# A change to a kernel

A Trainium2 kernel in raw Bass. Each change is traced through the code before it is run; then its result is given, and at the end why.

## The kernel

This version passes the check below. Parts that the changes do not touch are left out, as marked.

~~~python
from contextlib import ExitStack
import concourse.bass as bass
from concourse import mybir
F32 = mybir.dt.float32
BF16 = mybir.dt.bfloat16
ALU = mybir.AluOpType
ACT = mybir.ActivationFunctionType
AX = mybir.AxisListType.X
P = 128
EPS = 1e-5
MASK_WEIGHT = 1000000.0
def decoder_layer(nc, x, ctx_in, mask, attn_w, attn_b, cross_w, cross_b, Wg, W1, b1, W2, b2, out):
    B, T, C = x.shape
# ... lines 14 to 16 left out
    CT = C // P
    NT = B * T // P
    TB = T // P
    E, _, HID = W1.shape
    HT = HID // P
    G = 4
    NG = H // G
    BLOCKS = B * NG
    HALF = 512
    UNITS = BLOCKS * (T // HALF)
    QT = HALF // P
    STACK = 6 * DH
    SCALE = float(DH) ** -0.5
    BLOCK_COLS = G * T
    with ExitStack() as scope:
        def sb(name, shape, dt=F32):
            return scope.enter_context(nc.sbuf_tensor(name, shape, dt))
        def sem(name):
            return scope.enter_context(nc.semaphore(name))
        def dram(name, shape, dt):
            return nc.dram_tensor(name, shape, dt).ap()
# ... lines 38 to 45 stand in the diff
        big_f = big[:].bitcast(F32)
# ... lines 47 to 54 stand in the diff
        bias_col = sb("bias_col", [P, 4, CT])
        bias_row = sb("bias_row", [P, 2, C])
        o_sb = sb("o_sb", [P, HALF])
        alpha = sb("alpha", [P, 8])
        stat = sb("stat", [P, 2, G * QT])
        mparts = sb("mparts", [P, 2, P // (G * QT), G * QT], BF16)
        minus_one = sb("minus_one", [P, G * QT])
        mres = sb("mres", [P, 2, G * QT])
        m_rows = sb("m_rows", [P, 2, P], BF16)
        rsum = sb("rsum", [P, QT, G])
        head_mask = sb("head_mask", [P, P // DH])
# ... lines 66 to 71 stand in the diff
        split = y_flat[:, 1024:4096].bitcast(BF16).rearrange("p (s j q) -> p s j q", s=4, j=3)
# ... lines 73 to 80 stand in the diff
            pos[0] += n
            return big_f[:, pos[0] - n:pos[0]]
        w1_sb = carve(E * CT * HID).rearrange("p (e a h) -> p e a h", e=E, a=CT)
        q2t = carve(CT * B * T).rearrange("p (a t) -> p a t", a=CT)
        pt = carve(H * HALF).rearrange("p (h q) -> p h q", h=H)
# ... lines 86 to 97 left out
        yt = carve(2 * C).rearrange("p (s a q) -> p s a q", s=2, a=CT)
        assert pos[0] <= big_f.shape[1]
        pos[0] = E * CT * HID
        SLOT_TILES = (2 * B * T + E * (P - 1)) // P
        w2_sb = carve(E * HT * C).rearrange("p (e a c) -> p e a c", e=E, a=HT)
# ... lines 103 to 112 stand in the diff
        ones = carve(P)
        many = carve(E * 48).rearrange("p (a b) -> p a b", b=48)
# ... lines 115 to 129 stand in the diff
        s_sign, s_bin = sem("s_sign"), sem("s_bin")
        s_ones = sem("s_ones")
        t_ready, t_evac = sem("t_ready"), sem("t_evac")
        qk_ready, hi_done, r_done, mid_done, lo_done = (sem(n) for n in ("qk_ready", "hi_done", "r_done", "mid_done", "lo_done"))
        part_stored = [sem(f"part_stored{i}") for i in range(4)]
        vp_ready, v_evac = sem("vp_ready"), sem("v_evac")
        v_stored = [sem(f"v_stored{i}") for i in range(2)]
        stack_loaded = sem("stack_loaded")
        v_loaded = [sem(f"v_loaded{i}") for i in range(2)]
        st_ready, exp_done, pv_done, o_copied = sem("st_ready"), sem("exp_done"), sem("pv_done"), sem("o_copied")
        sm_ready, sm_free, dve_own = sem("sm_ready"), sem("sm_free"), sem("dve_own")
        pool_own, parts_done = sem("pool_own"), sem("parts_done")
        rows_stored = sem("rows_stored")
        rows_loaded = [sem(f"rows_loaded{i}") for i in range(2)]
        x_biased = sem("x_biased")
        yt_ready, yt_evac, pj_ready, added, ln_done, xt_ready, xt_evac = (
            sem(n) for n in ("yt_ready", "yt_evac", "pj_ready", "added", "ln_done", "xt_ready", "xt_evac"))
        ld_ctx, c_ready, c_evac, kv_done = sem("ld_ctx"), sem("c_ready"), sem("c_evac"), sem("kv_done")
        q2_ready, q2_evac = sem("q2_ready"), sem("q2_evac")
        s2_ready, sc_done, mx_done, sub_done, exp2_done, ptr_ready, ptr_evac = (
            sem(n) for n in ("s2_ready", "sc_done", "mx_done", "sub_done", "exp2_done", "ptr_ready", "ptr_evac"))
# ... lines 151 to 157 stand in the diff
        xs_t, xst_evac, up_ready, hid_done, hid_tr, relu_done, down_ready, y_biased = (
# ... lines 159 to 165 stand in the diff
        SM_UNIT = G * QT + 2
        SM_FIRST = 2 * G * QT
# ... lines 168 to 185 left out
        def _(sp):
# ... lines 187 to 208 left out
            def load_stacks(n):
                for m, stack, parts in ((0, q_stack, (0, 0, 0, 1, 1, 2)), (1, k_stack, (0, 1, 2, 0, 1, 0))):
# ... lines 211 to 221 stand in the diff
                if b == 0:
                    for s in range(4):
                        sp.wait_ge(part_stored[s], 32)
                    load_stacks(0)
                for j in range(4 * b, 4 * b + 4):
# ... lines 227 to 233 stand in the diff
                sp.dma_start(v_ring[:, q], v_heads[bass.ds(n, 1)].rearrange("o (k p) c -> p (o k) c", p=P)
                             ).then_inc(v_loaded[q], 16)
            def move_rows(n, q, u, pos_=MT_POS):
# ... lines 237 to 239 left out
                dst = q_stack[STACK:STACK + 3, bass.ds(n * BLOCK_COLS, BLOCK_COLS)].rearrange("p (h t) -> p h t", h=G)
# ... lines 241 to 271 left out
            for i, b in enumerate((cross_b[2], cross_b[3])):
                sp.dma_start(bias2_row[:, i, :], b.rearrange("(o c) -> o c", o=1).broadcast_to([P, C])).then_inc(ld_ctx, 16)
# ... lines 274 to 277 left out
            sp.dma_start(wg_sb, Wg.rearrange("(a p) e -> p a e", p=P)).then_inc(ld_wg, 16)
            sp.dma_start(b1_rows, b1.rearrange("(o e) h -> o (e h)", o=1).broadcast_to([P, E * HID])).then_inc(ld_w2, 16)
# ... lines 280 to 301 stand in the diff
            sp.wait_ge(out_stored, 16 * NT)
        @block.gpsimd
        def _(pool):
            own = [0]
            def link(ins):
# ... lines 307 to 314 stand in the diff
            pool.wait_ge(s_ident, 1)
            nc.gpsimd.tensor_copy(ident_b[:], ident[:]).then_inc(s_identb, 1)
            link(nc.gpsimd.memset(head_mask[:], SCALE))
            link(nc.gpsimd.affine_select(out=head_mask[:], in_=head_mask[:], compare_op=ALU.is_ge, fill=0.0, base=0,
                                         pattern=[[-DH, P // DH]], channel_multiplier=1))
            nc.gpsimd.affine_select(out=head_mask[:], in_=head_mask[:], compare_op=ALU.is_ge, fill=0.0, base=DH - 1,
# ... lines 321 to 326 stand in the diff
            pool.wait_ge(ld_bias, 6 * 16)
            for t in range(NT):
                nc.gpsimd.tensor_tensor(x_sb[:, t, :], x_sb[:, t, :], bias_row[:, 1, :], ALU.add).then_inc(x_biased, 1)
            def shifts(q, u, rounds, mt_done=None):
                pool.wait_ge(sm_free, mt_done)
                base = own[0]
                m, a, r = stat[:, q], mparts[:, q], mres[:, q]
                nc.gpsimd.tensor_tensor(a[:, 0], m, minus_one[:], ALU.mult).then_inc(pool_own, 1)
                pool.wait_ge(pool_own, rounds + 1)
                nc.gpsimd.tensor_tensor(r, m, a[:, 0], ALU.add).then_inc(pool_own, 1)
# ... lines 337 to 358 left out
            for t in range(NT):
                pool.wait_ge(xt_ready, t + 1)
                nc.gpsimd.tensor_tensor(x_sb[:, t, :], x_sb[:, t, :], bias2_row[:, 1, :], ALU.add).then_inc(x_biased, 1)
            for j in range(2 * NT):
                pool.wait_ge(mx_done, j + 1)
                nc.gpsimd.tensor_tensor(sc[:, j % 4], sc[:, j % 4],
                                        mx2[:, j % 4, :].unsqueeze(2).broadcast_to([P, HB, S2]), ALU.subtract).then_inc(sub_done, 1)
            pool.wait_ge(y2_done, 4 * NG)
            link(nc.gpsimd.iota(upto_i, [[1, 48]], base=0, channel_multiplier=0))
            nc.gpsimd.tensor_copy(upto, upto_i).then_inc(s_upto, 1)
# ... lines 369 to 391 stand in the diff
            nc.scalar.activation(w_bin[:, :, :, :], w_raw[:, 0:4], ACT.Sign).then_inc(s_sign, 1)
            act.wait_ge(ld_bias, 6 * 16)
            for k in range(16):
                act.wait_ge(t_ready, k + 1)
                if k < 8:
                    a, g = k // 4, k % 4
                    dst = xt[:, a, 512 * g:512 * (g + 1)]
                    src = psum[:, k % 4, :]
                else:
                    m = (k - 8 + 4) % 8
                    dst = wt[:, m]
                    src = psum[:, k % 4, :].rearrange("p (a o) -> p a o", a=CT)
# ... lines 404 to 407 left out
            for j in range(16):
# ... lines 409 to 412 left out
                nc.scalar.activation(split[:, j % 4, 0], psum[:, 4 + j % 4, :], ACT.Identity,
                                     bias=bias_col[:, m, a:a + 1]).then_inc(hi_done, 1)
# ... lines 415 to 420 left out
            def exps(n, q, first=False, pos_=OT_POS):
                u = n * 2 + q
                for kt in range(TB):
                    for h in range(G):
# ... lines 425 to 428 left out
                        nc.scalar.activation(probs[:, kt % 2 * G + h, :], psum[:, ST_BANK + i % 3, :], ACT.Exp,
                                             scale=SCALE).then_inc(exp_done, 1)
# ... lines 431 to 439 left out
            exps(BLOCKS - 1, 0)
            exps(BLOCKS - 1, 1, pos_=0)
            act.wait_ge(sm_ready, sm_index(UNITS - 2, 2, False) + 1)
            copy_o(UNITS - 1)
# ... lines 444 to 463 stand in the diff
            for a in range(CT):
                act.wait_ge(c_ready, 2 + a)
                nc.scalar.activation(k2t[:, a], psum[:, 7 if a else 6, 0:B * S2].rearrange("p (b k) -> p b k", b=B),
                                     ACT.Identity, bias=bias_col[:, 3, a:a + 1]).then_inc(c_evac, 1)
            for j in range(8):
                a, ch = j // 4, j % 4
                act.wait_ge(q2_ready, j + 1)
                nc.scalar.activation(q2t[:, a, 512 * ch:512 * (ch + 1)], psum[:, j % 4, :], ACT.Identity,
                                     bias=bias_col[:, 2, a:a + 1]).then_inc(q2_evac, 1)
# ... lines 473 to 517 left out
            with act.Fori(1, (SLOT_TILES - 3) // 2) as m:
                xst_copy(m * 2 + 2, 0)
                relu(m * 2 + 1, 1)
                xst_copy(m * 2 + 3, 1)
                relu(m * 2 + 2, 0)
# ... lines 523 to 530 stand in the diff
            def link(ins):
                own[0] += 1
                ins.then_inc(dve_own, 1)
                dve.wait_ge(dve_own, own[0])
# ... lines 535 to 576 left out
            def shift_row(q, k, slot):
                dve.wait_ge(sm_ready, k + 1)
                rows = psum[0:3 * G * QT, 2 * slot, :].bitcast(BF16)[:, 0:P]
                nc.vector.tensor_copy(m_rows[0:3 * G * QT, q], rows).then_inc(sm_free, 1)
            def normalise(n, q, k, slot, own_value):
# ... lines 582 to 585 left out
                dst = y[:, q * QT:(q + 1) * QT, bass.ds(n, 1), :]
# ... lines 587 to 617 left out
            normalise(BLOCKS - 1, 1, k0 + 3, 1, start + UNITS - 1)
            own[0] = start + UNITS
            def norm_stats(t, k):
                if k >= 4:
# ... lines 622 to 634 stand in the diff
                        dve.wait_ge(x_biased, k + 1)
# ... lines 636 to 644 stand in the diff
                    dve.wait_ge(c_evac, 2 + a)
                    nc.vector.tensor_tensor(k2bd[:, b, a].rearrange("p (h k) -> p h k", h=HB),
                                            k2t[:, a, b].unsqueeze(1).broadcast_to([P, HB, S2]),
                                            head_mask[:].unsqueeze(2).broadcast_to([P, HB, S2]), ALU.mult).then_inc(kv_done, 1)
            dve.wait_ge(ld_ctx, 16 * (B + 3))
            for b in range(B):
                dve.wait_ge(c_ready, 2 + CT + b)
                nc.vector.tensor_tensor(v2[0:S2, b, :, 0:DH], psum[0:S2, 4 + b, 0:C].rearrange("p (h d) -> p h d", h=H),
                                        bias2_row[0:S2, 0, :].rearrange("p (h d) -> p h d", h=H), ALU.add).then_inc(kv_done, 1)
# ... lines 654 to 666 left out
            def cross_norm(c):
                for g in range(NG):
# ... lines 669 to 675 left out
                    nc.vector.tensor_tensor(y[:, half * QT:(half + 1) * QT, b * NG + g, :].rearrange("p t (h d) -> p t h d", h=G),
                                            o[:, :, :, 0:DH], rsum[:].unsqueeze(3).broadcast_to([P, QT, G, DH]), ALU.mult).then_inc(y2_done, 1)
            for j in range(2 * NT + LAG):
                if j < 2 * NT:
# ... lines 680 to 753 stand in the diff
                if not (isinstance(i, int) and i < 2):
                    dve.wait_ge(ys_stored[s], ys_turn(i, s))
# ... lines 756 to 762 stand in the diff
            down_bias(0, 0)
            up_bias(2, 0)
            down_bias(1, 1)
            with dve.Fori(1, (SLOT_TILES - 1) // 2) as m:
                up_bias(m * 2 + 1, 1)
                down_bias(m * 2, 0)
# ... lines 769 to 784 stand in the diff
            pe.wait_ge(s_identb, 1)
            for k in range(16):
# ... lines 787 to 793 left out
                else:
# ... lines 795 to 798 left out
                    src = w_bin[:, m] if m < 4 else w_raw[:, m]
# ... lines 800 to 834 left out
            def shift_tile(q, k, slot, parts):
                pe.wait_ge(parts_done, parts)
                pe.wait_ge(sm_free, k - 1)
                dst = psum[:, 2 * slot, :].bitcast(BF16)[:, 0:P]
# ... lines 839 to 912 left out
            def project(stage):
                base, m = stage * NT, 3 + 4 * stage
                if stage == 0:
                    pe.wait_ge(sm_free, k0 + 4)
# ... lines 917 to 945 stand in the diff
                for b in range(B):
                    mm = pe.transpose(psum[:, 6, (a * B + b) * S2:(a * B + b + 1) * S2], ctx_sb[0:S2, b, a * P:(a + 1) * P], ident[0:S2, 0:S2])
# ... lines 948 to 1012 left out
            for j in range(2 * NT + LAG):
                if j < 2 * NT:
                    cross_s(j)
                if j >= LAG:
                    cross_t(j - LAG)
# ... lines 1018 to 1035 stand in the diff
                    pe.wait_ge(xst_evac, i - 1)
                for a in range(CT):
                    mm = pe.transpose(psum[:, 6 + s, a * P:(a + 1) * P], xs_in[:, s, a * P:(a + 1) * P], ident[:])
                mm.then_inc(xs_t, 1)
# ... lines 1040 to 1105 left out
~~~

## The check

Each version is built for the chip and then run in the instruction-level simulator with its race detector on. The run must end, and the outputs must be finite and agree with the reference within bounds. A version can fail by a data race, a semaphore race, a deadlock, NaN or inf, wrong values, a read of memory that it has not written, or a refusal by the build. The simulator fills memory that was never written with NaN and refuses most reads of bytes that still belong to an earlier tile.

## Change 1, to the kernel above

~~~diff
--- before.py
+++ after.py
@@ -38,8 +38,9 @@
         qk_parts = dram("qk_parts", (2, 3, B, C, T), BF16)
         v_heads = dram("v_heads", (BLOCKS, T, G * 32), F32)
         shift_rows = dram("shift_rows", (2, 3 * G * QT, P), BF16)
-        x_sorted = dram("x_sorted", ((2 * B * T + E * (P - 1)) // P, P, C), F32)
-        y_sorted = dram("y_sorted", ((2 * B * T + E * (P - 1)) // P, P, C), F32)
+        ROOM = B * T + P
+        x_sorted = dram("x_sorted", (E * ROOM, C + 2), F32)
+        y_token = dram("y_token", (2 * B * T + E * P, C), F32)
         big = sb("big", [P, 2 * BLOCKS * BLOCK_COLS], BF16)
         q_stack = big[:, 0:BLOCKS * BLOCK_COLS]
         k_stack = big[:, BLOCKS * BLOCK_COLS:]
@@ -47,8 +48,10 @@
         xt = sb("xt", [P, CT, B * T])
         probs = xt[:].rearrange("p a t -> p (a t)").rearrange("p (s q) -> p s q", q=HALF)
         v_ring = sb("v_ring", [P, 2, T // P, G * 32])
+        number = sb("number", [P, NT], mybir.dt.int32)
         y = sb("y", [P, TB, BLOCKS, G * DH])
-        x_sb = sb("x_sb", [P, NT, C])
+        x_ext = sb("x_ext", [P, NT, C + 2])
+        x_sb = x_ext[:, :, 0:C]
         wt = sb("wt", [P, 8, CT, C])
         ident = sb("ident", [P, P])
         ident_b = sb("ident_b", [P, P], BF16)
@@ -66,6 +69,8 @@
         bn = sb("bn", [P, 4, 6])
         mv = sb("mv", [P, 4, 2])
         std = sb("std", [P, 4])
+        waited = sb("waited", [P, 2])
+        shift = sb("shift", [P, 4])
         y_flat = y[:].rearrange("p t n c -> p (t n c)")
         w_raw = y_flat.rearrange("p (m a c) -> p m a c", m=8, a=CT)
         resid = y_flat[:, 0:1024].rearrange("p (s q) -> p s q", s=2)
@@ -73,8 +78,6 @@
         v_flat = v_ring[:].rearrange("p s k c -> p (s k c)")
         w_bin = v_flat.rearrange("p (m a c) -> p m a c", m=4, a=CT)
         v_stage = v_flat.rearrange("p (s k h d) -> p s k h d", s=2, k=2, h=H)
-        zeros = q_stack[:, (BLOCKS - 1) * BLOCK_COLS:].bitcast(F32)
-        ZERO_STORES = -(-((2 * B * T + E * (P - 1)) // P) // 8)
         psum = scope.enter_context(nc.psum_tensor("psum", [P, 8, 512], F32))
         pos = [0]
         def carve(n):
@@ -103,10 +106,11 @@
         b1_rows = carve(E * HID)
         b2_rows = carve(E * C)
         wg_sb = carve(CT * E).rearrange("p (a e) -> p a e", a=CT)
-        route = carve(10 * NT * E).rearrange("p (n t e) -> p n t e", n=10, t=NT)
-        prob, prob2, first, second, chosen, before, scan_a, scan_b, weigh, counts = (route[:, i] for i in range(10))
+        route = carve(8 * NT * E).rearrange("p (n t e) -> p n t e", n=8, t=NT)
+        prob, others, first, second, chosen, before, weigh, logits = (route[:, i] for i in range(8))
         rows = carve(10 * NT).rearrange("p (n t) -> p n t", n=10)
-        row_a, top1, top2, share1, share2, place1, place2, row_b, row_c, row_d = (rows[:, i] for i in range(10))
+        row_a, top1, top2, share1, share2, place1, place2, best, row_b, row_c = (rows[:, i] for i in range(10))
+        upto_row = carve((NT + 1) * E).rearrange("p (t e) -> p t e", e=E)
         upto = carve(48)
         upto_i = carve(48).bitcast(mybir.dt.int32)
         earlier = carve(P)
@@ -115,15 +119,29 @@
         e_rows = carve(4 * E).rearrange("p (n e) -> p n e", n=4)
         tile_e = carve(48)
         tile_expert = carve(48).bitcast(mybir.dt.int32)
+        tile_row = carve(48)
+        tile_place = carve(48).bitcast(mybir.dt.int32)
+        real = carve(48)
+        fill_row = carve(E).bitcast(mybir.dt.int32)
+        fill = carve(E * (C + 2)).rearrange("p (e c) -> p e c", e=E)
+        fill_id = carve(E).bitcast(mybir.dt.int32)
+        of_two = carve(2)
+        dest = carve(2).bitcast(mybir.dt.uint32)
         places = carve(2 * NT).bitcast(mybir.dt.uint32).rearrange("p (k t) -> p k t", k=2)
-        xs_in = carve(2 * C).rearrange("p (s c) -> p s c", s=2)
-        xst = carve(2 * C).rearrange("p (s a q) -> p s a q", s=2, a=CT)
-        hid = carve(2 * HID).rearrange("p (s h) -> p s h", s=2)
-        hid_t = carve(2 * HID).rearrange("p (s a q) -> p s a q", s=2, a=HT)
-        y_out = carve(2 * C).rearrange("p (s c) -> p s c", s=2)
         assert pos[0] <= YT_AT
-        pos[0] = E * CT * HID + 8 * C
-        gathered = big_f[:, E * CT * HID:E * CT * HID + 8 * C].rearrange("p (s k c) -> p s k c", s=4, k=2)
+        xt_flat = xt[:].rearrange("p a t -> p (a t)")
+        pos[0] = 0
+        def carve_xt(n):
+            pos[0] += n
+            return xt_flat[:, pos[0] - n:pos[0]]
+        xs_in = carve_xt(2 * (C + 2)).rearrange("p (s c) -> p s c", s=2)
+        xst = carve_xt(2 * C).rearrange("p (s a q) -> p s a q", s=2, a=CT)
+        hid = carve_xt(2 * HID).rearrange("p (s h) -> p s h", s=2)
+        hid_t = carve_xt(2 * HID).rearrange("p (s a q) -> p s a q", s=2, a=HT)
+        y_out = carve_xt(2 * C).rearrange("p (s c) -> p s c", s=2)
+        assert pos[0] <= CT * B * T
+        gathered = big_f[:, 0:2 * NT * C].rearrange("p (k t c) -> p t k c", k=2, t=NT)
+        assert 2 * NT * C <= E * CT * HID
         s_ident, s_identb = sem("s_ident"), sem("s_identb")
         s_hm = sem("s_hm")
         ld_x, ld_w, ld_bias = sem("ld_x"), sem("ld_w"), sem("ld_bias")
@@ -151,7 +169,8 @@
         pv2_ready, o2_copied, ot_ready, y2_done = (sem(n) for n in ("pv2_ready", "o2_copied", "ot_ready", "y2_done"))
         mask_scaled, v2_ones = sem("mask_scaled"), sem("v2_ones")
         ld_w1, ld_w2, ld_wg = sem("ld_w1"), sem("ld_w2"), sem("ld_wg")
-        zeros_set, zeros_stored, s_upto, s_tri = (sem(n) for n in ("zeros_set", "zeros_stored", "s_upto", "s_tri"))
+        s_upto, s_tri, s_fill, fill_known, fill_stored, tiles_known = (
+            sem(n) for n in ("s_upto", "s_tri", "s_fill", "fill_known", "fill_stored", "tiles_known"))
         lg_ready, lg_sub, lg_exp, mask_ready, ranks_ready, placed, scattered = (
             sem(n) for n in ("lg_ready", "lg_sub", "lg_exp", "mask_ready", "ranks_ready", "placed", "scattered"))
         xs_loaded = [sem(f"xs_loaded{i}") for i in range(2)]
@@ -159,7 +178,8 @@
             sem(n) for n in ("xs_t", "xst_evac", "up_ready", "hid_done", "hid_tr", "relu_done", "down_ready", "y_biased"))
         ys_stored = [sem(f"ys_stored{i}") for i in range(2)]
         got = [sem(f"got{i}") for i in range(4)]
-        mixed = sem("mixed")
+        mixed, scaled, first_added, rstd_ready, dest_done, compared = (
+            sem(n) for n in ("mixed", "scaled", "first_added", "rstd_ready", "dest_done", "compared"))
         out_stored, stats_done, sqrt_done = sem("out_stored"), sem("stats_done"), sem("sqrt_done")
         x_tok = x.rearrange("b (t p) c -> p (b t) c", p=P)
         out_tok = out.rearrange("b (t p) c -> p (b t) c", p=P)
@@ -211,11 +231,6 @@
                     for j, part in enumerate(parts):
                         sp.dma_start(stack_block(stack[DH * j:DH * (j + 1)], n).rearrange("d (h t) -> d h t", h=G),
                                      by_block[m, part, bass.ds(n, 1)].rearrange("o d h t -> (o d) h t")).then_inc(stack_loaded, 16)
-            sp.wait_ge(zeros_set, 1)
-            for i in range(0, SLOT_TILES, 8):
-                k = min(8, SLOT_TILES - i)
-                sp.dma_start(x_sorted[i:i + k].rearrange("k p c -> p k c"),
-                             zeros[:, 0:k * C].rearrange("p (k c) -> p k c", k=k)).then_inc(zeros_stored, 16)
             for b in range(B):
                 for j in range(8 * b, 8 * b + 8):
                     store_parts(j)
@@ -227,7 +242,6 @@
                     store_v(j)
             for s in range(4):
                 sp.wait_ge(part_stored[s], 64)
-            sp.wait_ge(zeros_stored, 16 * ZERO_STORES)
             sp.wait_ge(stack_loaded, STACK_LOADS)
             load_stacks(1)
             def load_v(n, q):
@@ -280,22 +294,34 @@
             for e in range(E):
                 sp.dma_start(w2_sb[:, e], W2[e].rearrange("(a p) c -> p a c", p=P)).then_inc(ld_w2, 16)
             sp.dma_start(b2_rows, b2.rearrange("(o e) c -> o (e c)", o=1).broadcast_to([P, E * C])).then_inc(ld_w2, 16)
+            sp.wait_ge(s_fill, 1)
+            sp.wait_ge(fill_known, 1)
+            for e in range(E):
+                row = sp.value_load(fill_row[0:1, e:e + 1], min_val=e * ROOM, max_val=e * ROOM + B * T)
+                sp.dma_start(x_sorted[bass.ds(row, P)], fill[:, e]).then_inc(fill_stored, 16)
+            sp.wait_ge(tiles_known, 1)
             sp.wait_ge(scattered, 2 * NT * 16)
-            for i in range(2):
-                sp.dma_start(xs_in[:, i], x_sorted[i]).then_inc(xs_loaded[i], 16)
-            def expert_io(i, s, load=True):
-                if load:
-                    sp.wait_ge(xs_t, i + 1)
-                    sp.dma_start(xs_in[:, s], x_sorted[bass.ds(i + 2, 1)].rearrange("o p c -> p (o c)")).then_inc(xs_loaded[s], 16)
-                if not (isinstance(i, int) and i == 0):
-                    sp.wait_ge(y_biased, i)
-                    sp.dma_start(y_sorted[bass.ds(i - 1, 1)].rearrange("o p c -> p (o c)"), y_out[:, 1 - s]).then_inc(ys_stored[1 - s], 16)
-            expert_io(0, 0)
+            sp.wait_ge(fill_stored, E * 16)
+            def load_tile(i, s):
+                place = sp.value_load(tile_place[0:1, bass.ds(i, 1)], min_val=0, max_val=E * ROOM // P - 1)
+                sp.dma_start(xs_in[:, s], x_sorted.rearrange("(n p) c -> n p c", p=P)[bass.ds(place, 1)].rearrange("o p c -> p (o c)")
+                             ).then_inc(xs_loaded[s], 16)
+            load_tile(0, 0)
+            load_tile(1, 1)
+            def next_tile(i, s):
+                sp.wait_ge(xs_t, i + 1)
+                sp.wait_ge(dest_done, i + 1)
+                load_tile(i + 2, s)
+            next_tile(0, 0)
             with sp.Fori(0, (SLOT_TILES - 3) // 2) as m:
-                expert_io(m * 2 + 1, 1)
-                expert_io(m * 2 + 2, 0)
-            for i in range(SLOT_TILES - 2, SLOT_TILES + 1):
-                expert_io(i, i % 2, load=False)
+                next_tile(m * 2 + 1, 1)
+                next_tile(m * 2 + 2, 0)
+            for s in range(2):
+                sp.wait_ge(ys_stored[s], 16 * ((SLOT_TILES + 1 - s) // 2))
+            by_choice = y_token[0:2 * B * T].rearrange("(k t p) c -> k p t c", k=2, p=P)
+            for g in range(4):
+                for k in range(2):
+                    sp.dma_start(gathered[:, 4 * g:4 * g + 4, k], by_choice[k, :, 4 * g:4 * g + 4]).then_inc(got[g], 16)
             for g in range(NT):
                 sp.wait_ge(ln_done, 2 * NT + g + 1)
                 sp.dma_start(out_tok[:, g:g + 1, :], x_sb[:, g:g + 1, :]).then_inc(out_stored, 16)
@@ -307,8 +333,6 @@
                 own[0] += 1
                 ins.then_inc(pool_own, 1)
                 pool.wait_ge(pool_own, own[0])
-            nc.gpsimd.memset(zeros, 0.0).then_inc(zeros_set, 1)
-            pool.wait_ge(zeros_set, 1)
             link(nc.gpsimd.memset(ident[:], 0.0))
             nc.gpsimd.affine_select(out=ident[:], in_=ident[:], compare_op=ALU.not_equal, fill=1.0, base=0,
                                     pattern=[[-1, P]], channel_multiplier=1).then_inc(s_ident, 1)
@@ -321,6 +345,8 @@
                                     pattern=[[DH, P // DH]], channel_multiplier=-1).then_inc(s_hm, 1)
             link(nc.gpsimd.memset(minus_one[:], -1.0))
             link(nc.gpsimd.memset(mparts[:], 0.0))
+            link(nc.gpsimd.iota(number[:], [[P, NT]], base=B * T, channel_multiplier=1))
+            link(nc.gpsimd.tensor_copy(x_ext[:, :, C], number[:]))
             nc.gpsimd.memset(k_stack[STACK:STACK + 3, :], 1.0).then_inc(s_ones, 1)
             pool.wait_ge(s_ones, 1)
             pool.wait_ge(t_ready, 8)
@@ -369,23 +395,31 @@
             link(nc.gpsimd.memset(ones, 1.0))
             nc.gpsimd.affine_select(out=earlier, in_=ones, compare_op=ALU.is_ge, fill=0.0, base=-1,
                                     pattern=[[1, P]], channel_multiplier=-1).then_inc(s_tri, 1)
-            pool.wait_ge(placed, 1)
-            pool.wait_ge(zeros_stored, 16 * ZERO_STORES)
-            pool.wait_ge(ln_done, 2 * NT)
+            link(nc.gpsimd.memset(fill, 0.0))
+            link(nc.gpsimd.iota(fill_id, [[P, E]], base=2 * B * T, channel_multiplier=1))
+            link(nc.gpsimd.tensor_copy(fill[:, :, C], fill_id))
+            nc.gpsimd.memset(fill[:, :, C + 1], -1.0).then_inc(s_fill, 1)
+            for g in range(NT // 4):
+                pool.wait_ge(placed, g + 1)
+                for t in range(4 * g, 4 * g + 4):
+                    for k in range(2):
+                        pool.indirect_dma_start(out=x_sorted[:, :],
+                                                out_offset=bass.IndirectOffsetOnAxis(ap=places[:, k, t:t + 1], axis=0),
+                                                in_=x_ext[:, t, :], in_offset=None).then_inc(scattered, 16)
+            def store_results(i, s):
+                pool.wait_ge(y_biased, i + 1)
+                if not (isinstance(i, int) and i == 0):
+                    pool.wait_ge(ys_stored[1 - s], (i + (1 - s)) * 8)
+                nc.gpsimd.tensor_tensor(waited[:, s:s + 1], minus_one[:, 0:1], minus_one[:, 0:1], ALU.add)
+                pool.indirect_dma_start(out=y_token[:, :], out_offset=bass.IndirectOffsetOnAxis(ap=dest[:, s:s + 1], axis=0),
+                                        in_=y_out[:, s], in_offset=None).then_inc(ys_stored[s], 16)
+            store_results(0, 0)
+            with pool.Fori(0, (SLOT_TILES - 1) // 2) as m:
+                store_results(m * 2 + 1, 1)
+                store_results(m * 2 + 2, 0)
             for t in range(NT):
-                for k in range(2):
-                    pool.indirect_dma_start(out=x_sorted.rearrange("n p c -> (n p) c"),
-                                            out_offset=bass.IndirectOffsetOnAxis(ap=places[:, k, t:t + 1], axis=0),
-                                            in_=x_sb[:, t, :], in_offset=None).then_inc(scattered, 16)
-            for s in range(2):
-                pool.wait_ge(ys_stored[s], 16 * ((SLOT_TILES + 1 - s) // 2))
-            for t in range(NT):
-                if t >= 4:
-                    pool.wait_ge(mixed, 2 * (t - 3))
-                for k in range(2):
-                    pool.indirect_dma_start(out=gathered[:, t % 4, k], out_offset=None,
-                                            in_=y_sorted.rearrange("n p c -> (n p) c"),
-                                            in_offset=bass.IndirectOffsetOnAxis(ap=places[:, k, t:t + 1], axis=0)).then_inc(got[t % 4], 16)
+                pool.wait_ge(scaled, t + 1)
+                nc.gpsimd.tensor_tensor(x_sb[:, t, :], x_sb[:, t, :], gathered[:, t, 0], ALU.add).then_inc(first_added, 1)
         @block.scalar
         def _(act):
             act.wait_ge(ld_w, 16 * 8)
@@ -444,20 +478,26 @@
             def norm_sqrt(k):
                 act.wait_ge(stats_done, k + 1)
                 nc.scalar.activation(std[:, k % 4:k % 4 + 1], mv[:, k % 4, 1:2], ACT.Sqrt, bias=EPS).then_inc(sqrt_done, 1)
+            def norm_apply(t, k):
+                act.wait_ge(rstd_ready, k + 1)
+                nc.scalar.activation(x_sb[:, t, :], x_sb[:, t, :], ACT.Identity, bias=shift[:, k % 4:k % 4 + 1],
+                                     scale=std[:, k % 4:k % 4 + 1]).then_inc(ln_done, 1)
             def proj_copies(stage):
                 base = stage * NT
-                for t in range(NT + 2):
+                for t in range(NT + 5):
                     if t < NT:
                         act.wait_ge(yt_ready, base + t + 1)
                         if base + t >= 2:
                             act.wait_ge(pj_ready, base + t - 1)
                         nc.scalar.copy(yt[:, t % 2], psum[:, t % 2, 0:C].rearrange("p (a q) -> p a q", a=CT)).then_inc(yt_evac, 1)
-                    if 1 <= t <= NT:
-                        norm_sqrt(base + t - 1)
-                    if t >= 2:
-                        act.wait_ge(xt_ready, base + t - 1)
-                        nc.scalar.copy(xt[:, :, (t - 2) * P:(t - 1) * P],
-                                       psum[:, 4 + t % 2, 0:C].rearrange("p (a q) -> p a q", a=CT)).then_inc(xt_evac, 1)
+                    if 2 <= t < NT + 2:
+                        norm_sqrt(base + t - 2)
+                    if 3 <= t < NT + 3:
+                        norm_apply(t - 3, base + t - 3)
+                    if t >= 5:
+                        act.wait_ge(xt_ready, base + t - 4)
+                        nc.scalar.copy(xt[:, :, (t - 5) * P:(t - 4) * P],
+                                       psum[:, 4 + (t - 5) % 2, 0:C].rearrange("p (a q) -> p a q", a=CT)).then_inc(xt_evac, 1)
             proj_copies(0)
             act.wait_ge(c_ready, 1)
             nc.scalar.copy(ctx_t[:, :, :, :], psum[:, 6, 0:CT * B * S2].rearrange("p (a b k) -> p a b k", a=CT, b=B)).then_inc(c_evac, 1)
@@ -523,8 +563,14 @@
             xst_copy(SLOT_TILES - 1, (SLOT_TILES - 1) % 2)
             relu(SLOT_TILES - 2, SLOT_TILES % 2)
             relu(SLOT_TILES - 1, (SLOT_TILES - 1) % 2)
-            for t in range(NT):
-                norm_sqrt(2 * NT + t)
+            for t in range(NT + 3):
+                if t < NT:
+                    act.wait_ge(got[t // 4], 32)
+                    nc.scalar.activation(gathered[:, t, 0], gathered[:, t, 0], ACT.Identity, scale=share1[:, t:t + 1]).then_inc(scaled, 1)
+                if 2 <= t < NT + 2:
+                    norm_sqrt(2 * NT + t - 2)
+                if t >= 3:
+                    norm_apply(t - 3, 2 * NT + t - 3)
         @block.vector
         def _(dve):
             own = [0]
@@ -622,13 +668,13 @@
                     dve.wait_ge(ln_done, k - 3)
                 link(nc.vector.bn_stats(bn[:, k % 4], x_sb[:, t, :]))
                 nc.vector.bn_aggr(mv[:, k % 4], bn[:, k % 4]).then_inc(stats_done, 1)
-            def norm_apply(t, k):
+            def norm_post(k):
                 dve.wait_ge(sqrt_done, k + 1)
                 link(nc.vector.reciprocal(std[:, k % 4:k % 4 + 1], std[:, k % 4:k % 4 + 1]))
-                nc.vector.tensor_scalar(x_sb[:, t, :], x_sb[:, t, :], mv[:, k % 4, 0:1], std[:, k % 4:k % 4 + 1],
-                                        ALU.subtract, ALU.mult).then_inc(ln_done, 1)
-            def residual(stage):
-                for t in range(NT + 1):
+                nc.vector.scalar_tensor_tensor(out=shift[:, k % 4:k % 4 + 1], in0=mv[:, k % 4, 0:1], scalar=-1.0,
+                                               in1=std[:, k % 4:k % 4 + 1], op0=ALU.mult, op1=ALU.mult).then_inc(rstd_ready, 1)
+            def residual(stage, last_step, also=None):
+                for t in range(last_step + 1):
                     k = stage * NT + t
                     if t < NT:
                         dve.wait_ge(pj_ready, k + 1)
@@ -636,9 +682,11 @@
                         nc.vector.tensor_tensor(x_sb[:, t, :], x_sb[:, t, :], psum[:, 2 + t % 2, 0:C], ALU.add).then_inc(added, 1)
                         dve.wait_ge(added, k + 1)
                         norm_stats(t, k)
-                    if t >= 1:
-                        norm_apply(t - 1, k - 1)
-            residual(0)
+                    if 2 <= t < NT + 2:
+                        norm_post(k - 2)
+                    if also is not None:
+                        also(t)
+            residual(0, NT + 1)
             dve.wait_ge(s_hm, 1)
             for b in range(B):
                 for a in range(CT):
@@ -680,74 +728,98 @@
                     cross_scores(j)
                 if j >= LAG and (j - LAG) % 8 == 7:
                     cross_norm((j - LAG) // 8)
-            residual(1)
-            dve.wait_ge(lg_ready, 1)
-            dve.wait_ge(s_upto, 1)
-            lg = psum[:, 6, 0:NT * E].rearrange("p (t e) -> p t e", e=E)
+            number_of = e_rows[:, 0].unsqueeze(1)
             def bc(v, n=E):
                 return v.unsqueeze(2).broadcast_to([P, v.shape[1], n])
-            link(nc.vector.tensor_scalar(e_rows[:, 0], upto[:, 0:E], -1.0, float(E), ALU.mult, ALU.add))
-            rank = e_rows[:, 0].unsqueeze(1).broadcast_to([P, NT, E])
-            link(nc.vector.reduce_max(row_a, lg, AX))
-            nc.vector.tensor_tensor(prob, lg, bc(row_a), ALU.subtract).then_inc(lg_sub, 1)
+            def choose(g):
+                ts = slice(4 * g, 4 * g + 4)
+                if g == 0:
+                    dve.wait_ge(s_upto, 1)
+                    link(nc.vector.tensor_scalar(e_rows[:, 0], upto[:, 0:E], -1.0, float(E), ALU.mult, ALU.add))
+                    link(nc.vector.tensor_scalar(upto_row[:, 0], upto[:, 0:E], float(ROOM), None, ALU.mult))
+                dve.wait_ge(lg_ready, 4 * g + 4)
+                link(nc.vector.tensor_copy(logits[:, ts], psum[:, 6 + g % 2, 0:4 * E].rearrange("p (t e) -> p t e", e=E)))
+                for values_, one, top in ((logits, first, best), (others, second, row_b)):
+                    link(nc.vector.reduce_max(top[:, ts], values_[:, ts], AX))
+                    link(nc.vector.tensor_tensor(one[:, ts], values_[:, ts], bc(top[:, ts]), ALU.is_equal))
+                    link(nc.vector.tensor_tensor(one[:, ts], one[:, ts], number_of.broadcast_to([P, 4, E]), ALU.mult))
+                    link(nc.vector.reduce_max(row_a[:, ts], one[:, ts], AX))
+                    link(nc.vector.tensor_tensor(one[:, ts], one[:, ts], bc(row_a[:, ts]), ALU.is_equal))
+                    if one is first:
+                        link(nc.vector.tensor_scalar(x_ext[:, ts, C + 1], row_a[:, ts], -1.0, float(E), ALU.mult, ALU.add))
+                        link(nc.vector.scalar_tensor_tensor(out=others[:, ts], in0=one[:, ts], scalar=-3e38, in1=values_[:, ts],
+                                                            op0=ALU.mult, op1=ALU.add))
+                nc.vector.tensor_tensor(chosen[:, ts], first[:, ts], second[:, ts], ALU.add).then_inc(mask_ready, 1)
+            def place(g):
+                ts = slice(4 * g, 4 * g + 4)
+                dve.wait_ge(ranks_ready, g + 1)
+                for t in range(4 * g, 4 * g + 4):
+                    link(nc.vector.tensor_tensor(upto_row[:, t + 1], upto_row[:, t],
+                                                 psum[:, 6 + g % 2, (8 + t % 4) * E:(9 + t % 4) * E], ALU.add))
+                link(nc.vector.tensor_tensor(before[:, ts], upto_row[:, ts],
+                                             psum[:, 6 + g % 2, 4 * E:8 * E].rearrange("p (t e) -> p t e", e=E), ALU.add))
+                for one, where in ((first, place1), (second, place2)):
+                    link(nc.vector.tensor_tensor(weigh[:, ts], one[:, ts], before[:, ts], ALU.mult))
+                    link(nc.vector.reduce_sum(where[:, ts], weigh[:, ts], AX))
+                nc.vector.tensor_copy(places[:, :, ts], rows[:, 5:7, ts]).then_inc(placed, 1)
+            def router(t):
+                if t >= 9 and (t - 9) % 4 == 0:
+                    choose((t - 9) // 4)
+                if t >= 11 and (t - 11) % 4 == 0:
+                    place((t - 11) // 4)
+            residual(1, NT + 7, router)
+            nc.vector.tensor_copy(fill_row, upto_row[:, NT]).then_inc(fill_known, 1)
+            nc.vector.tensor_tensor(prob, logits, bc(best), ALU.subtract).then_inc(lg_sub, 1)
+            total, tiles, ends, other = (e_rows[:, i] for i in range(4))
+            link(nc.vector.tensor_tensor(total, upto_row[:, NT], upto_row[:, 0], ALU.subtract))
+            link(nc.vector.tensor_scalar(total, total, 1.0 / P, None, ALU.mult))
+            begun = many[:, :, 0:NT]
+            link(nc.vector.tensor_tensor(begun, bc(total, NT), upto[:, 0:NT].unsqueeze(1).broadcast_to([P, E, NT]), ALU.is_gt))
+            link(nc.vector.reduce_sum(tiles, begun, AX))
+            a, z = tiles, ends
+            step = 1
+            while step < E:
+                link(nc.vector.tensor_copy(z[:, 0:step], a[:, 0:step]))
+                link(nc.vector.tensor_tensor(z[:, step:], a[:, step:], a[:, 0:E - step], ALU.add))
+                a, z = z, (other if z is ends else ends)
+                step *= 2
+            link(nc.vector.tensor_scalar(row_c[:, 0:1], a[:, E - 1:E], -1.0, None, ALU.add))
+            tile_no = real[:, 0:SLOT_TILES]
+            link(nc.vector.tensor_tensor(tile_no, upto[:, 0:SLOT_TILES], row_c[:, 0:1].broadcast_to([P, SLOT_TILES]), ALU.min))
+            of_tile = many.rearrange("p a b -> p (a b)")[:, 0:SLOT_TILES * (E - 1)].rearrange("p (i e) -> p i e", e=E - 1)
+            link(nc.vector.tensor_tensor(of_tile, a[:, 0:E - 1].unsqueeze(1).broadcast_to([P, SLOT_TILES, E - 1]),
+                                         bc(tile_no, E - 1), ALU.is_le))
+            link(nc.vector.reduce_sum(tile_e[:, 0:SLOT_TILES], of_tile, AX))
+            starts = z
+            link(nc.vector.tensor_scalar(starts, tiles, -1.0, float(ROOM // P), ALU.mult, ALU.add))
+            link(nc.vector.tensor_tensor(of_tile, of_tile, starts[:, 0:E - 1].unsqueeze(1).broadcast_to([P, SLOT_TILES, E - 1]), ALU.mult))
+            link(nc.vector.reduce_sum(tile_row[:, 0:SLOT_TILES], of_tile, AX))
+            link(nc.vector.tensor_tensor(tile_row[:, 0:SLOT_TILES], tile_row[:, 0:SLOT_TILES], tile_no, ALU.add))
+            link(nc.vector.tensor_copy(tile_place[:, 0:SLOT_TILES], tile_row[:, 0:SLOT_TILES]))
+            nc.vector.tensor_copy(tile_expert[:, 0:SLOT_TILES], tile_e[:, 0:SLOT_TILES]).then_inc(tiles_known, 1)
             dve.wait_ge(lg_exp, 1)
             link(nc.vector.reduce_sum(row_a, prob, AX))
             link(nc.vector.reciprocal(row_a, row_a))
             link(nc.vector.tensor_tensor(prob, prob, bc(row_a), ALU.mult))
-            for pr, one, top in ((prob, first, top1), (prob2, second, top2)):
-                link(nc.vector.reduce_max(top, pr, AX))
-                link(nc.vector.tensor_tensor(one, pr, bc(top), ALU.is_equal))
-                link(nc.vector.tensor_tensor(one, one, rank, ALU.mult))
-                link(nc.vector.reduce_max(row_a, one, AX))
-                link(nc.vector.tensor_tensor(one, one, bc(row_a), ALU.is_equal))
-                if one is first:
-                    link(nc.vector.scalar_tensor_tensor(out=prob2, in0=one, scalar=-2.0, in1=pr, op0=ALU.mult, op1=ALU.add))
-            nc.vector.tensor_tensor(chosen, first, second, ALU.add).then_inc(mask_ready, 1)
+            for one, top in ((first, top1), (second, top2)):
+                link(nc.vector.tensor_tensor(weigh, one, prob, ALU.mult))
+                link(nc.vector.reduce_sum(top, weigh, AX))
             link(nc.vector.tensor_tensor(row_a, top1, top2, ALU.add))
             link(nc.vector.reciprocal(row_a, row_a))
             link(nc.vector.tensor_tensor(share1, top1, row_a, ALU.mult))
             link(nc.vector.tensor_tensor(share2, top2, row_a, ALU.mult))
-            dve.wait_ge(ranks_ready, 1)
-            link(nc.vector.tensor_copy(counts, psum[:, 5, 0:NT * E].rearrange("p (t e) -> p t e", e=E)))
-            src, dst = counts, scan_a
-            shift = 1
-            while shift < NT:
-                link(nc.vector.tensor_copy(dst[:, 0:shift], src[:, 0:shift]))
-                link(nc.vector.tensor_tensor(dst[:, shift:], src[:, shift:], src[:, 0:NT - shift], ALU.add))
-                src, dst = dst, (scan_b if dst is scan_a else scan_a)
-                shift *= 2
-            total, tiles, ends, other = (e_rows[:, i] for i in range(4))
-            link(nc.vector.tensor_scalar(total, src[:, NT - 1], 1.0 / P, None, ALU.mult))
-            begun = many[:, :, 0:NT]
-            link(nc.vector.tensor_tensor(begun, bc(total, NT), upto[:, 0:NT].unsqueeze(1).broadcast_to([P, E, NT]), ALU.is_gt))
-            link(nc.vector.reduce_sum(tiles, begun, AX))
-            a, z = tiles, ends
-            shift = 1
-            while shift < E:
-                link(nc.vector.tensor_copy(z[:, 0:shift], a[:, 0:shift]))
-                link(nc.vector.tensor_tensor(z[:, shift:], a[:, shift:], a[:, 0:E - shift], ALU.add))
-                a, z = z, (other if z is ends else ends)
-                shift *= 2
-            of_tile = many.rearrange("p a b -> p (a b)")[:, 0:SLOT_TILES * (E - 1)].rearrange("p (i e) -> p i e", e=E - 1)
-            link(nc.vector.tensor_tensor(of_tile, a[:, 0:E - 1].unsqueeze(1).broadcast_to([P, SLOT_TILES, E - 1]),
-                                         bc(upto[:, 0:SLOT_TILES], E - 1), ALU.is_le))
-            link(nc.vector.reduce_sum(tile_e[:, 0:SLOT_TILES], of_tile, AX))
-            link(nc.vector.tensor_copy(tile_expert[:, 0:SLOT_TILES], tile_e[:, 0:SLOT_TILES]))
-            link(nc.vector.tensor_tensor(z, a, tiles, ALU.subtract))
-            link(nc.vector.tensor_scalar(z, z, float(P), None, ALU.mult))
-            link(nc.vector.tensor_tensor(before, src, counts, ALU.subtract))
-            link(nc.vector.tensor_tensor(before, before, z.unsqueeze(1).broadcast_to([P, NT, E]), ALU.add))
-            link(nc.vector.tensor_tensor(before, before, psum[:, 4, 0:NT * E].rearrange("p (t e) -> p t e", e=E), ALU.add))
-            for one, place in ((first, place1), (second, place2)):
-                link(nc.vector.tensor_tensor(weigh, one, before, ALU.mult))
-                link(nc.vector.reduce_sum(place, weigh, AX))
-            nc.vector.tensor_copy(places[:, :, :], rows[:, 5:7]).then_inc(placed, 1)
             def up_bias(i, s):
                 e = dve.value_load(tile_expert[0:1, bass.ds(i, 1)], min_val=0, max_val=E - 1)
                 dve.wait_ge(up_ready, i + 1)
                 if not (isinstance(i, int) and i < 2):
                     dve.wait_ge(hid_tr, i - 1)
                 nc.vector.tensor_tensor(hid[:, s], psum[:, s, :], b1_rows[:, bass.ds(e * HID, HID)], ALU.add).then_inc(hid_done, 1)
+                nc.vector.tensor_tensor(of_two[:, s:s + 1], xs_in[:, s, C + 1:C + 2], tile_e[:, bass.ds(i, 1)], ALU.is_equal).then_inc(compared, 1)
+                dve.wait_ge(compared, i + 1)
+                if not (isinstance(i, int) and i < 2):
+                    dve.wait_ge(ys_stored[s], ys_turn(i, s))
+                nc.vector.scalar_tensor_tensor(out=dest[:, s:s + 1], in0=of_two[:, s:s + 1], scalar=-float(B * T),
+                                               in1=xs_in[:, s, C:C + 1], op0=ALU.mult, op1=ALU.add).then_inc(dest_done, 1)
             def down_bias(i, s):
                 e = dve.value_load(tile_expert[0:1, bass.ds(i, 1)], min_val=0, max_val=E - 1)
                 dve.wait_ge(down_ready, i + 1)
@@ -756,7 +828,7 @@
                 nc.vector.tensor_tensor(y_out[:, s], psum[:, 4 + s, 0:C], b2_rows[:, bass.ds(e * C, C)], ALU.add).then_inc(y_biased, 1)
             def ys_turn(i, s):
                 return (i - s) * 8
-            dve.wait_ge(placed, 1)
+            dve.wait_ge(tiles_known, 1)
             dve.wait_ge(ld_w2, 16 * (2 + E))
             up_bias(0, 0)
             up_bias(1, 1)
@@ -769,16 +841,15 @@
                 up_bias(m * 2 + 2, 0)
                 down_bias(m * 2 + 1, 1)
             down_bias(SLOT_TILES - 1, 0)
-            for t in range(NT + 1):
+            for t in range(NT + 2):
                 if t < NT:
-                    dve.wait_ge(got[t % 4], 32 * (t // 4 + 1))
-                    for k, share in enumerate((share1, share2)):
-                        nc.vector.scalar_tensor_tensor(out=x_sb[:, t, :], in0=gathered[:, t % 4, k], scalar=share[:, t:t + 1],
-                                                       in1=x_sb[:, t, :], op0=ALU.mult, op1=ALU.add).then_inc(mixed, 1)
-                        dve.wait_ge(mixed, 2 * t + k + 1)
+                    dve.wait_ge(first_added, t + 1)
+                    nc.vector.scalar_tensor_tensor(out=x_sb[:, t, :], in0=gathered[:, t, 1], scalar=share2[:, t:t + 1],
+                                                   in1=x_sb[:, t, :], op0=ALU.mult, op1=ALU.add).then_inc(mixed, 1)
+                    dve.wait_ge(mixed, t + 1)
                     norm_stats(t, 2 * NT + t)
-                if t >= 1:
-                    norm_apply(t - 1, 2 * NT + t - 1)
+                if t >= 2:
+                    norm_post(2 * NT + t - 2)
         @block.tensor
         def _(pe):
             pe.wait_ge(s_ident, 1)
@@ -917,29 +988,53 @@
                     pe.wait_ge(exp_done, 32 * UNITS)
                 else:
                     pe.wait_ge(y2_done, 4 * NG)
-                for t in range(NT + 2):
-                    k = base + t
-                    b, tt = t // TB, t % TB
+                for t in range(NT + (8 if stage else 4)):
                     if t < NT:
+                        k = base + t
+                        b, tt = t // TB, t % TB
                         if k >= 2:
                             pe.wait_ge(yt_evac, k - 1)
                         for a in range(CT):
                             mm = pe.transpose(psum[:, t % 2, a * P:(a + 1) * P],
                                               y[:, tt, b * NG + 2 * a:b * NG + 2 * a + 2, :].rearrange("p n c -> p (n c)"), ident[:])
                         mm.then_inc(yt_ready, 1)
+                    if 1 <= t <= NT:
+                        k = base + t - 1
                         pe.wait_ge(yt_evac, k + 1)
                         if k >= 2:
                             pe.wait_ge(added, k - 1)
                         for a in range(CT):
-                            mm = pe.matmul(psum[:, 2 + t % 2, 0:C], yt[:, t % 2, a, :], wt[:, m, a, :], start=(a == 0), stop=(a == CT - 1))
+                            mm = pe.matmul(psum[:, 2 + (t - 1) % 2, 0:C], yt[:, (t - 1) % 2, a, :], wt[:, m, a, :], start=(a == 0), stop=(a == CT - 1))
                         mm.then_inc(pj_ready, 1)
-                    if t >= 2:
-                        pe.wait_ge(ln_done, k - 1)
-                        if k >= 4:
-                            pe.wait_ge(xt_evac, k - 3)
+                    if 4 <= t < NT + 4:
+                        k = base + t - 4
+                        pe.wait_ge(ln_done, k + 1)
+                        if k >= 2:
+                            pe.wait_ge(xt_evac, k - 1)
                         for a in range(CT):
-                            mm = pe.transpose(psum[:, 4 + t % 2, a * P:(a + 1) * P], x_sb[:, t - 2, a * P:(a + 1) * P], ident[:])
+                            mm = pe.transpose(psum[:, 4 + t % 2, a * P:(a + 1) * P], x_sb[:, t - 4, a * P:(a + 1) * P], ident[:])
                         mm.then_inc(xt_ready, 1)
+                    if stage == 1:
+                        router(t)
+            def router(step):
+                if 6 <= step < NT + 6:
+                    t = step - 6
+                    if t == 0:
+                        pe.wait_ge(ld_wg, 16)
+                    pe.wait_ge(xt_evac, NT + t + 1)
+                    if t >= 8 and t % 4 == 0:
+                        pe.wait_ge(placed, t // 4 - 1)
+                    for a in range(CT):
+                        mm = pe.matmul(psum[:, 6 + t // 4 % 2, t % 4 * E:(t % 4 + 1) * E], xt[:, a, t * P:(t + 1) * P], wg_sb[:, a, :], start=(a == 0), stop=(a == CT - 1))
+                    mm.then_inc(lg_ready, 1)
+                if step >= 11 and (step - 11) % 4 == 0:
+                    g = (step - 11) // 4
+                    pe.wait_ge(mask_ready, g + 1)
+                    if g == 0:
+                        pe.wait_ge(s_tri, 1)
+                    four = chosen[:, 4 * g:4 * g + 4].rearrange("p t e -> p (t e)")
+                    pe.matmul(psum[:, 6 + g % 2, 4 * E:8 * E], earlier, four, start=True, stop=True)
+                    pe.matmul(psum[:, 6 + g % 2, 8 * E:12 * E], ones, four, start=True, stop=True).then_inc(ranks_ready, 1)
             project(0)
             pe.wait_ge(ld_ctx, 16 * (B + 3))
             for a in range(CT):
@@ -1018,18 +1113,8 @@
                     if (j - LAG) % 8 == 7:
                         cross_pv((j - LAG) // 8)
             project(1)
-            pe.wait_ge(xt_evac, 2 * NT)
-            pe.wait_ge(ld_wg, 16)
-            for t in range(NT):
-                for a in range(CT):
-                    mm = pe.matmul(psum[:, 6, t * E:(t + 1) * E], xt[:, a, t * P:(t + 1) * P], wg_sb[:, a, :], start=(a == 0), stop=(a == CT - 1))
-            mm.then_inc(lg_ready, 1)
-            pe.wait_ge(mask_ready, 1)
-            pe.wait_ge(s_tri, 1)
-            flat = chosen.rearrange("p t e -> p (t e)")
-            pe.matmul(psum[:, 4, 0:NT * E], earlier, flat, start=True, stop=True)
-            pe.matmul(psum[:, 5, 0:NT * E], ones, flat, start=True, stop=True).then_inc(ranks_ready, 1)
-            pe.wait_ge(placed, 1)
+            pe.wait_ge(tiles_known, 1)
+            pe.wait_ge(lg_sub, 1)
             def tokens_in(i, s, loaded):
                 pe.wait_ge(xs_loaded[s], loaded)
                 if not (isinstance(i, int) and i < 2):
~~~

### Trace

1. Hunks in diff order.
 - DRAM: `x_sorted` becomes (E*ROOM, C+2), and `y_token` replaces `y_sorted`.
 - SBUF: `number`, `x_ext` (with `x_sb` as a view), `waited` and `shift` are new. `zeros` is removed.
 - Carving: `route` shrinks to 8 parts. `upto_row`, the tile tables, `fill`, `of_two` and `dest` are added. `xs_in`, `xst`, `hid`, `hid_t` and `y_out` move into `xt`, and `gathered` moves to the start of `big_f`.
 - Semaphores: the `zeros_*` pair goes. `s_fill`, `fill_known`, `fill_stored`, `tiles_known`, `scaled`, `first_added`, `rstd_ready`, `dest_done` and `compared` come.
 - SP: zero stores go. Fill stores, `load_tile`, `next_tile` and eight plain loads of `gathered` come. The result stores leave SP.
 - Pool: the numbering, the fill rows, the grouped scatter, `store_results` with an indirect store, and the first add.
 - ACT: `norm_apply`, a longer `proj_copies`, and the scaling by `share1`.
 - DVE: `norm_post`, `choose`, `place`, the tile tables, and the `dest` computation in `up_bias`.
 - PE: a deeper pipeline in `project`, and `router` in banks 6 and 7.

2. Shapes. The two 8-step halves of the passing code give B*T=2048, NT=16 and C=256. `q_stack[STACK:STACK+3]` must fit 128 partitions, so 6*DH+3 ≤ 128 and DH=32 is impossible. DH=16 gives STACK=96, H=16, NG=4 and BLOCKS=8, and y holds 8*8*64=4096, which matches `y_flat`. Then `big_f` has 32768 columns. `psum[:, s, :]` added to HID columns gives HID=512. `assert 2 * NT * C <= E * CT * HID` needs 8192 ≤ 1024*E. E is not printed. With E=8, SLOT_TILES=(4096+1016)//128=39, which is odd, as `down_bias(SLOT_TILES - 1, 0)` requires. E=8 is used below.

3. Carve room. `xt` receives 516+512+1024+1024+512=3588 columns, at most 4096. In `big_f` the moved buffers free 3584 columns and `route` frees 256. The largest addition is `fill`, 8*258=2064, then `upto_row` 136, and the remaining tables are about 200. The carve total therefore falls. New SBUF tensors add a few hundred bytes. This closes.

4. Slot arithmetic. ROOM=2176, so an expert region is 17 tiles. `upto_row[:, 0]` is e*2176, and `place` adds group counts and ranks. `fill_row` is at most e*2176+2048, and 128 rows more end exactly at (e+1)*2176. The `value_load` bound matches. A padding row has id 4096+128e+p and expert -1. `y_token` has 4096+1024=5120 rows, so the last id 5119 is inside. A token row carries 2048+token, and `dest` subtracts 2048 when `of_two` is 1, so first choices land in rows 0..2047. All values are exact in fp32.

5. Can PE, ACT and DVE lock in the new pipeline? For g=0, `choose(0)` runs at DVE step 9 and needs token 3's logits, issued at PE step 9. DVE step 9 also needs `pj_ready` for token 9, issued at PE step 10. PE step 10 needs `ln_done` for token 6, which comes from `norm_post` at DVE step 8. PE step 11 then needs `mask_ready` 1 and `ln_done` for token 7. `norm_post` for token 7 stands ahead of `also(t)` in DVE step 9, and `choose(0)` there waits only for PE step 9. `place(0)` at DVE step 11 needs the ranks from PE step 11 and `pj_ready` for token 11 from PE step 12, whose `ln_done` for token 8 comes from DVE step 10. The last rank is PE step 23 (`range(NT + 8)`), and DVE ends at step 23 (`NT + 7`). No cycle.

6. PSUM banks 6 and 7. Logits of token 8 return to bank 6 after `pe.wait_ge(placed, t // 4 - 1)`, i.e. placed ≥ 1, so group 0 has been read. Ranks are issued after `mask_ready`, behind the DVE copy of the logits. Each group closes before the next opens, so the clearing of written-bits by a start loses no partial sum.

7. `shift` and `std` have four slots. `norm_post(k-2)` reuses slot k-6, and `norm_stats` for k has waited `ln_done` ≥ k-3, covering indices through k-4. The slot is free. ACT reads after `rstd_ready`.

8. Is `xt` free when SP writes `xs_in`? The last logits matmul reading `xt` leads to `lg_ready`, `choose(3)`, `placed` 4, the last scatter, and `sp.wait_ge(scattered, 2 * NT * 16)`. It is ordered. Columns C and C+1 of `x_ext` are written by Pool's linked copy and by `choose` before `placed`. Reuse of `xs_in` waits on both `xs_t` and `dest_done`.

9. Now the result stores. The only increment of either store semaphore is the indirect DMA's `.then_inc(ys_stored[s], 16)`. The calls are `store_results(0, 0)`, then `store_results(m * 2 + 1, 1)` and `store_results(m * 2 + 2, 0)`, for m=0..18. The wait is `pool.wait_ge(ys_stored[1 - s], (i + (1 - s)) * 8)`. Does it ask for what the preceding store supplies?
 - i=1, s=1: asks `ys_stored[0]` ≥ (1+0)*8=8. Tile 0 supplies 16.
 - i=2, s=0: asks `ys_stored[1]` ≥ (2+1)*8=24. Only tile 1 has been stored, supplying 16.
 - i=3, s=1: would ask `ys_stored[0]` ≥ 24, where 32 is due.
 - i=38, s=0: would ask `ys_stored[1]` ≥ 312. Tiles 1..37 are 19 stores, 304.
 Even tiles ask for 8 more than can exist.

10. Can another increment rescue i=2? The SP stores that incremented `ys_stored` are deleted with `expert_io`. The next increment of `ys_stored[1]` is tile 3's store, which stands behind the stuck wait on the same Pool stream. The value stays at 16 and the wait for 24 never passes. Compare `ys_turn(i, s)`, (i-s)*8, on the same parity: 16 at i=2, which tile 0 meets, so DVE does deliver `y_biased` 3. Pool really reaches the wait.

11. What follows: DVE's `up_bias(4, 0)` needs `ys_stored[0]` ≥ 32, which is tile 2's store. DVE stops, `dest_done` stops, SP stops, and PE starves. Before that, the i=1 wait of 8 is a partial DMA count. The Trainium skill's DMA page says an intermediate value does not tell which bytes have landed, so this wait alone does not order tile 1's store behind tile 0's. Their rows are distinct unless the clamp repeats the last tile, and that happens only near the end. A detector that treats the whole of `y_token` as written could still report here, so this is a possible earlier finding.

12. Remaining places. `gathered` loads wait for both final `ys_stored` counts, 20*16 and 19*16, which would be right had all stores run. They overwrite `w1_sb` after PE has finished. The new Pool operands are SBUF only. The tail's `scaled`, `first_added` and `mixed` chain orders each token's adds.

13. Weighing. The wait for 24 on a semaphore that holds 16 is met on every schedule and nothing can raise it. The partial wait at i=1 is only a possible race report. The forecast is a hang: Pool stops at tile 2 in `store_results` and the other engines stop behind it.

Verdict before the run: it deadlocks (chance of passing: 3 in 100).

### Result

The version deadlocked.

~~~text
DeadlockException: Deadlock detected!
simulate(): machine quiescent with 7 timeline(s) still parked — deadlock:
  Core 0: PL waits for an instruction of its own.
  The program has branches, so an instruction said to be still to come may never run.
  Core 0: PL is stuck at I-1065 (TensorTensor, kernel.py:413): ys_stored1 (Sem193) is 16 and must be >= 24. PL I-1058 (DMACopy, kernel.py:414) adds 16 on each pass of its loop, and PL is stuck in that loop at I-1065.
  Core 0: PE is stuck at I-7615 (RegisterAlu, just before kernel.py:1123): xs_loaded0 (Sem182) is 48 and must be >= 64. SP I-636 (DMACopy, kernel.py:307) adds 16 on each pass of its loop, and SP is stuck in that loop at I-8012.
  Core 0: SP is stuck at I-8012 (FusedRegOps, just before kernel.py:306): dest_done (Sem202) is 4 and must be >= 5. DVE I-4131 (TensorScalarPtr, kernel.py:821) adds 1 on each pass of its loop, and DVE is stuck in that loop at I-4199; 1 more instruction would add to it.
  Core 0: DVE is stuck at I-4199 (TensorScalarPtr, kernel.py:821): ys_stored0 (Sem192) is 16 and must be >= 32. PL I-1068 (DMACopy, kernel.py:414) would add 16, but comes 2 instructions after I-1065, where PL is stuck.
  Core 0: ACT is stuck at I-2436 (RegisterAlu, just before kernel.py:545): xs_t (Sem184) is 6 and must be >= 7. PE I-7618 (Matmult, kernel.py:1123) adds 1 on each pass of its loop, and PE is stuck in that loop at I-7615; 2 more instructions would add to it.
~~~

## Trying a fix

Steps 9 and 10 found it: PL's I-1065 is `store_results` at i=2, `ys_stored1` 16 against 24; the DVE line's `ys_stored0` 16 against 32 is step 11. Stores before tile i on the other parity number (i+s)/2, so the wait must ask (i+s)*8, also curing i=1.

~~~diff
--- before.py
+++ after.py
@@ -410,5 +410,5 @@
                 pool.wait_ge(y_biased, i + 1)
                 if not (isinstance(i, int) and i == 0):
-                    pool.wait_ge(ys_stored[1 - s], (i + (1 - s)) * 8)
+                    pool.wait_ge(ys_stored[1 - s], (i + s) * 8)
                 nc.gpsimd.tensor_tensor(waited[:, s:s + 1], minus_one[:, 0:1], minus_one[:, 0:1], ALU.add)
                 pool.indirect_dma_start(out=y_token[:, :], out_offset=bass.IndirectOffsetOnAxis(ap=dest[:, s:s + 1], axis=0),
~~~

The wait becomes 16 at i=1 and i=2, 32 at i=3, and 304 at i=38, exactly what the earlier stores supply, so each indirect store follows the whole previous one, clamped repeats included. `ys_turn` and SP's final 320 and 304 already agree. The risk is code that the hang kept from finishing: the loop's end, the loads of `gathered`, and the tail's three-engine chain. Recounting them shows no fault, so a pass is likely. Chance of passing: 85 in 100.

The patched version failed with a data race.

~~~text
RaceCondition: Single-core race (core 0)
WRITE(waited) without proper synchronization with prior op WRITE(waited) which is Pool instruction #203, but this WRITE is only synchronized with Pool instructions through #170.
Prior Instruction I-1036 :  PL TensorTensor wait:S[y_biased]>=1 out=[dt.float32@waited_set:[[2, 128], [1, 1]]] in=[dt.float32@minus_one_set:[[16, 128], [1, 1]], dt.float32@minus_one_set:[[16, 128], [1, 1]]] op=AluOpType.add 
Current Instruction I-1061 :  PL TensorTensor wait:S[ys_stored1]>=R[Pool_tmp_1050] out=[dt.float32@waited_set:[[2, 128], [1, 1]]] in=[dt.float32@minus_one_set:[[16, 128], [1, 1]], dt.float32@minus_one_set:[[16, 128], [1, 1]]] op=AluOpType.add 
~~~

### A second try, on top of the first

The deadlock is gone; a race it hid now shows. The prior line, I-1036, is the TensorTensor of `store_results(0, 0)`, waiting for `y_biased` 1. The current line, I-1061, is i=2, waiting for `ys_stored1`. Both write `waited[:, 0:1]`, yet that TensorTensor increments nothing. `ys_stored` counts only the indirect DMAs behind it, so Pool is synchronised through #170 while the earlier write is #203. The change's `nc.gpsimd.tensor_tensor(waited[:, s:s + 1]` brings this about for every i≥2. Each write needs a completion increment that the later one awaits. Pool's `pool_own` stands at `own[0]` after the last `link`; i earlier stores raise it by i, so tile i asks `own[0] + i`. Waiting before the TensorTensor leaves the indirect DMA's place behind it untouched. In `up_bias`, writes to `of_two` and `dest` already carry increments and waits.

~~~diff
--- before.py
+++ after.py
@@ -411,5 +411,6 @@
                 if not (isinstance(i, int) and i == 0):
                     pool.wait_ge(ys_stored[1 - s], (i + s) * 8)
-                nc.gpsimd.tensor_tensor(waited[:, s:s + 1], minus_one[:, 0:1], minus_one[:, 0:1], ALU.add)
+                pool.wait_ge(pool_own, i + own[0])
+                nc.gpsimd.tensor_tensor(waited[:, s:s + 1], minus_one[:, 0:1], minus_one[:, 0:1], ALU.add).then_inc(pool_own, 1)
                 pool.indirect_dma_start(out=y_token[:, :], out_offset=bass.IndirectOffsetOnAxis(ap=dest[:, s:s + 1], axis=0),
                                         in_=y_out[:, s], in_offset=None).then_inc(ys_stored[s], 16)
~~~

Tile 2 now waits for `own[0] + 2`, which counts the writes of tiles 0 and 1, and every later tile likewise. No printed Pool line uses `pool_own` afterwards. The new risk is the base: left-out lines likely keep `own[0]` exact, since the later `link` calls depend on it. Another race in the loop or the tail could still be hidden, but their printed chains recount well, so a pass is more likely than not. Chance of passing: 78 in 100.

The patched version passed the check.

The run confirms both cures together: all stores finish and the race report is gone (the patched version was not run on a chip). The first hunk alone ended in the race report. The second was not run alone, but it leaves the wait for 24 as it was. The base `own[0]` rests on left-out lines, and the pass bears it out. The second try says that each write needs a completion increment of its own. That is one way to order the writes, not the only one. Counting `own[0] + i` also awaits the write for tile i-1, one more than the reuse of a column needs. Tile i-1's indirect store is awaited anyway, so the printed lines show no overlap of stores given up. The run reports no other fault.

## Why change 1 failed

The deciding rule is in the code: a wait needs a value that its increments can reach before it. Before the change, SP issued the stores at slots fixed in `y_sorted`, after `y_biased`, and no store waited for the other parity; DVE's `ys_turn` guarded only the reuse of `y_out`. A chip would hang too, as this arithmetic does not depend on the simulator.

The second fault has its own rule: in the race detector, for two Pool compute instructions, a later write to the same bytes must come after a wait or an explicit drain that covers the completion of the earlier write, directly or through a chain of other waits. Here an increment on the write itself provides it. Queue order on Pool does not count for it, and neither does the completion of an indirect DMA issued behind that write. `waited` is new with the change, so nothing protected it earlier. No printed line reads `waited`, so this race touches no printed result. Every write to it also stores the same value, the sum of two `minus_one` entries. The second patch therefore adds the ordering that the check asks for and changes no value.

The trace in hindsight. The forecast was right. Steps 9 and 10 decided it, and step 11's chain agrees with the message. The possible race that step 11 named, the wait of 8 at i=1, was not reported before the deadlock; the patched version asks 16 there. Step 2 took E=8, which is not printed, but the failure at tile 2 does not depend on it. The trace did not examine the unlinked `waited` writes. The first try's run shows that they are reported once the hang is cured, and the patched version chains them through `pool_own`.

To carry over. When two alternating semaphores order one stream of DMA stores, tabulate the wait value against 16 times the earlier stores of that parity for i = 1, 2 and 3. A value above that sum hangs, and one below it leaves a store possibly unfinished. Then check, for every small SBUF tile rewritten in the same loop, that the next write comes after a wait or an explicit drain that covers the completion of the earlier one, directly or through other waits.
